# A change to a kernel

A Trainium2 kernel in raw Bass for eight cores. Each change is traced through the code before it is run; then its result is given, and at the end why.

## The inputs

The reference program's inputs, by name, type and shape, before any split over the cores:

~~~text
x: float32 [4, 512, 512]
ctx_1024: float32 [4, 512, 256]
fside_BxSx2_0: float32 [4, 512, 2]
L0_xattn_Wq: float32 [512, 512]
L0_xattn_Wkv: float32 [256, 1024]
L0_xattn_Wout: float32 [512, 512]
L0_xattn_bout: float32 [512]
L0_ffn_w1: float32 [2048, 512]
L0_ffn_w2: float32 [512, 2048]
L0_ffn_gamma: float32 [512]
~~~

## The kernel

This version passes the check below. Parts that the changes do not touch are left out, as marked.

~~~python
from contextlib import ExitStack
import math
import numpy as np
import concourse.bass as bass
# ... lines 5 to 11 stand in the diff
CORES = 8
P = 128
B, N, DIM = 4, 512, 512
CTX = 256
HEADS, HD = 32, 16
HIDDEN = 2048
SHARES = CORES // B
KEYS = N
QUERIES = N // SHARES
SPAN = KEYS + QUERIES
KT, QT = KEYS // P, QUERIES // P
TILES = KT + QT
CH, CCH, HCH = DIM // P, CTX // P, HIDDEN // P
HPC = P // HD
GH = 4
GROUPS = HEADS // GH
SLOTS = GROUPS
# ... lines 29 to 33 left out
PAIRED = 2
OCH = (GROUPS - PAIRED) // 2
W_LOADS = (0, 2048, 4096, 5120, 6144, 8192), (0, 2048, 4096, 6144, 8192)
SUM_PIECE = 1024
# ... lines 38 to 43 stand in the diff
QUARTERS = 4
QUARTER = HIDDEN // QUARTERS
QUANTIZED = ({"vector": (0,), "gpsimd": (1, 2, 3)}, {"vector": (0, 1), "gpsimd": (2, 3)})
SCALE = 1.0 / math.sqrt(HD)
FREQS = [float(np.float32(10000.0) ** np.float32(-i / 4)) for i in range(4)]
ROUND = 12582912.0
# ... lines 50 to 52 left out
LN_EPS = 1e-5
RMS_EPS = 1e-6
class Room:
    def __init__(self, free):
        self.free, self.at = free, 0
    def take(self, *shape):
        size = math.prod(shape)
        piece = self.free[:, self.at:self.at + size]
        self.at += size
        if len(shape) == 1:
            return piece
        names = "abcd"[:len(shape)]
        return piece.rearrange(f"p ({' '.join(names)}) -> p {' '.join(names)}", **dict(zip(names, shape)))
def build(nc, A):
    out_dram = nc.dram_tensor("out_dram", (OCH, 2 * GH, 2, HD, QUERIES), F32, kind="Internal").ap()
    with ExitStack() as ctx:
        sb = lambda name, shape, dt=F32: ctx.enter_context(nc.sbuf_tensor(name, shape, dt))
        ps = lambda name, banks=1: ctx.enter_context(nc.psum_tensor(name, [P, banks * 512], F32))
        sem = nc.alloc_semaphore
        ident = sb("ident", [P, P])
# ... lines 73 to 78 stand in the diff
        shift = sb("shift", [P, PAIRED, P])
        row_picks = sb("row_picks", [P, GH, PAIRED])
        own_rows = sb("own_rows", [P, PAIRED])
        filler = sb("filler", [P, 512], BF16)
        table_warmer = sb("table_warmer", [P, 2])
        wout = sb("wout", [P, OCH, DIM])
        wout_last = sb("wout_last", [P, DIM])
        o_last = sb("o_last", [P, QUERIES])
        inv_last = sb("inv_last", [P, QUERIES])
        q_t = sb("q_t", [P, SLOTS, GH, QUERIES], BF16)
        k_t = sb("k_t", [P, SLOTS, GH, KEYS], BF16)
        v = sb("v", [P, KT, HEADS, 2 * HD])
        weights = sb("weights", [P, KT, GH * QUERIES])
        neg_rows = sb("neg_rows", [P, 2, QUERIES], BF16)
        selector = sb("selector", [P, GH])
        neg_max = sb("neg_max", [P, GROUPS, A_TILES])
        neg_parts = sb("neg_parts", [P, GROUPS, QT, GH, 2], BF16)
        o_sb = sb("o_sb", [P, 2, QUERIES])
        o_t = sb("o_t", [P, OCH, QUERIES])
        sums_t = sb("sums_t", [P, OCH, QUERIES])
        stats = sb("stats", [P, QT, 6])
        mean_var = sb("mean_var", [P, QT, 2])
        var_eps = sb("var_eps", [P, QT])
        rstd = sb("rstd", [P, QT])
        bias = sb("bias", [P, DIM])
        gamma = sb("gamma", [P, DIM])
        h_largest = sb("h_largest", [P, QT, QUARTERS])
        w_sums1 = sb("w_sums1", [P, SUM_PIECES])
        w_sums2 = sb("w_sums2", [P, SUM_PIECES])
# ... lines 108 to 114 stand in the diff
        wv = early.take(CCH, DIM)
        ctx_t = early.take(CCH, KEYS)
        x_t = early.take(CH, QUERIES)
        xn = early.take(QT, DIM)
        junk = early.take(SUM_PIECE // 2).bitcast(BF16)
        table_room = Room(weights[:, :, :].rearrange("p k c -> p (k c)"))
        trig_t = table_room.take(2, SPAN)
        spread_trig = table_room.take(2, TILES, P)
        pos = table_room.take(TILES, 2)
        freqs = table_room.take(4)
        angle = table_room.take(2, TILES, 8)
        turns = table_room.take(2, TILES, 8)
        trig = table_room.take(2, TILES, 8)
        roped = Room(w_raw[:, 1, W_LOADS[1][1]:])
        rot = roped.take(3, SPAN)
        rot_b = roped.take(2, SPAN)
# ... lines 131 to 144 stand in the diff
        norm = late.take(QT)
        biggest = late.take(QT)
        limit = late.take(QT)
        floor = late.take(QT)
        to_int = late.take(QT)
        from_int = late.take(QT)
        h_biggest = late.take(QT)
# ... lines 152 to 158 stand in the diff
        ps_o = ps("ps_o")
        pos_landed, wk_landed, ctx_landed = sem("pos_landed"), sem("wk_landed"), sem("ctx_landed")
        x_landed = [sem(f"x_landed{n}") for n in range(QT)]
        wq_landed, wv_landed, wout_landed, const_landed = sem("wq_landed"), sem("wv_landed"), sem("wout_landed"), sem("const_landed")
        w_landed = [[sem(f"w_landed{m}_{c}") for c in range(len(W_LOADS[m]) - 1)] for m in range(2)]
        pool_step, consts_made, chain = sem("pool_step"), sem("consts_made"), sem("chain")
        angles_done, sines, trig_spread, trig_turned, tables = sem("angles_done"), sem("sines"), sem("trig_spread"), sem("trig_turned"), sem("tables")
        var_done, rstd_done, xn_done, xn_turned, xt_done = sem("var_done"), sem("rstd_done"), sem("xn_done"), sem("xn_turned"), sem("xt_done")
        k_done, q_done, v_done, v_copied = sem("k_done"), sem("q_done"), sem("v_done"), sem("v_copied")
        k_roped, q_roped, added = sem("k_roped"), sem("q_roped"), sem("added")
        first_added, first_high, first_rest = sem("first_added"), sem("first_high"), sem("first_rest")
        first_mid, first_low = sem("first_mid"), sem("first_low")
        high_done, mid_done = sem("high_done"), sem("mid_done")
# ... lines 172 to 179 stand in the diff
        neg_high, neg_ready, neg_turned, neg_copied = sem("neg_high"), sem("neg_ready"), sem("neg_turned"), sem("neg_copied")
        neg_landed = {g: sem(f"neg_landed{g}") for g in range(SPREAD_FROM, GROUPS)}
        b_done, exp_done, pv_done, o_copied = sem("b_done"), sem("exp_done"), sem("pv_done"), sem("o_copied")
        o_stored = [sem(f"o_stored{g}") for g in range(GROUPS)]
        o_landed = [sem(f"o_landed{c}") for c in range(OCH)]
        inverted, scaled, shift_made, sums_moved = sem("inverted"), sem("scaled"), sem("shift_made"), sem("sums_moved")
        inverted_last, scaled_last = sem("inverted_last"), sem("scaled_last")
        paired_masked, outputs_joined = sem("paired_masked"), sem("outputs_joined")
        rows_picked, rows_known = sem("rows_picked"), sem("rows_known")
        bias_added, wo_done, x1_copied, power_ready, powered = sem("bias_added"), sem("wo_done"), sem("x1_copied"), sem("power_ready"), sem("powered")
        centered_done, q_rounded, q_made, q_turned, q_copied = sem("centered_done"), sem("q_rounded"), sem("q_made"), sem("q_turned"), sem("q_copied")
        q_scaled, from_int_made, least_set = sem("q_scaled"), sem("from_int_made"), sem("least_set")
        h_done, gelu_done, h_scaled = sem("h_done"), sem("gelu_done"), sem("h_scaled")
        h_rounded = {engine: sem(f"h_rounded_{engine}") for engine in ("vector", "gpsimd")}
        h_made = [[sem(f"h_made{n}_{part}") for part in range(QUARTERS)] for n in range(QT)]
        h_turned, h_copied = sem("h_turned"), sem("h_copied")
        y_summed, y_done, y_stored = sem("y_summed"), sem("y_done"), sem("y_stored")
        term_rows = lambda term: slice(term, ROWS, TERMS)
        CHUNK_MOVED = 16 * 2 * TERMS
        v_bank = lambda kt: (ps_t, ps_o)[kt % 2]
        h_bank = lambda n, part: (ps_o, ps_t)[part % 2][:, 0:QUARTER // 2] if n == 0 else ps_b[part // 2][:, part % 2 * QUARTER:part % 2 * QUARTER + QUARTER // 2]
        quarters_by = lambda engine, n, part: sum(len(QUANTIZED[m][engine]) for m in range(n)) + QUANTIZED[n][engine].index(part) + 1
        xt_bank = lambda n: (ps_t[:, :], ps_b[1][:, KEYS:KEYS + DIM])[n]
        with nc.Block() as block:
            @block.sync
            def _(sp):
# ... lines 206 to 227 left out
                def load_w(m, c):
                    first, end = W_LOADS[m][c], W_LOADS[m][c + 1]
                    at = P * (m * CH * HIDDEN + first)
                    sp.dma_start(w_raw[:, m, first:end], A["w"][at:at + P * (end - first)].rearrange("(p k) -> p k", p=P)).then_inc(w_landed[m][c], 16)
                def spread_max(g):
                    sp.wait_ge(neg_copied, g + 1)
                    sp.dma_start(q_t[ROWS:ROWS + MROWS, g, :, :],
                                 neg_rows[ROWS:ROWS + MROWS, g % 2, :].unsqueeze(1).broadcast_to([MROWS, GH, QUERIES])).then_inc(neg_landed[g], 16)
                def store_out(g):
                    sp.wait_ge(o_copied, g + 1)
                    sp.dma_start(out_dram[g // 2, GH * (g % 2):GH * (g % 2) + GH].rearrange("h e d t -> (h e d) t"), o_sb[:, g % 2, :]).then_inc(o_stored[g], 16)
# ... lines 239 to 275 left out
                for g in range(1, GROUPS):
# ... lines 277 to 280 left out
                    if g == GROUPS - 5:
                        sp.dma_start(bias[:, :], A["bout"].partition_broadcast(P)).then_inc(const_landed, 16)
# ... lines 283 to 293 left out
            def _(pe):
# ... lines 295 to 315 left out
                def project_v(kt, halves=range(2)):
# ... lines 317 to 321 left out
                    for half in halves:
                        cols = bass.ts(half, DIM // 2)
# ... lines 324 to 351 left out
                def turn_max(g):
# ... lines 353 to 360 left out
                    rows = ps_t[ROWS:ROWS + MROWS, 0:QUERIES // 2].bitcast(BF16)
                    for t in range(QT):
                        tr = pe.transpose(rows[:, bass.ts(t, P)], neg_parts[:, g, t, :, :].rearrange("p h e -> p (h e)"), ident_bf[:, :])
                    tr.then_inc(neg_turned, 1)
                def logits_b(g, kt):
# ... lines 366 to 368 left out
                    if k < 2:
                        pe.wait_ge(k_roped, CH - 1 + k)
                        pe.wait_ge(q_roped, CH - 1 + k)
# ... lines 372 to 382 left out
                    for h in range(GH):
                        mm = pe.matmul(ps_b[k % 2][:, bass.ts(h, QUERIES)], k_t[0:ROWS + MROWS, g % SLOTS, h, bass.ts(kt, P)],
                                       q_t[0:ROWS + MROWS, g % SLOTS, h, :], start=True, stop=True)
                    mm.then_inc(b_done, 1)
                def values(g, kt):
# ... lines 388 to 392 left out
                    pe.wait_ge(exp_done, KT * g + kt + 1)
                    columns = v[:, kt, :, :].rearrange("p h d -> p (h d)")
                    for h in range(GH):
                        at = 2 * HD * (GH * g + h) - (HD if g == GROUPS - 1 else 0)
# ... lines 397 to 409 stand in the diff
                    pe.matmul(ps_t[:, 256 + m:257 + m], ones[:, :], w_sum[:, m:m + 1], start=True, stop=True, skip_group_check=True).then_inc(w_total, 1)
                def add_residual(n):
                    if n == 0:
                        pe.wait_ge(a_taken, A_TILES * GROUPS)
                    pe.wait_ge(bias_added, n + 1)
                    pe.matmul(ps_a[n][:, :], ident[:, :], x_in[:, n, :], start=True, stop=False)
                def project_out(n, c):
                    if n == 0 and c == 0:
                        pe.wait_ge(wout_landed, 32)
                    pe.wait_ge(scaled, c + 1)
                    pe.matmul(ps_a[n][:, :], o_t[:, c, bass.ts(n, P)], wout[:, c, :], start=False, stop=False)
                def project_last(n):
                    pe.wait_ge(scaled_last, n + 1)
                    pe.matmul(ps_a[n][:, :], o_last[:, bass.ts(n, P)], wout_last[:, :], start=False, stop=True).then_inc(wo_done, 1)
                def turn_q(n):
                    pe.wait_ge(q_made, n + 1)
                    rows = (ps_t, ps_o)[n][:, 0:DIM // 2].bitcast(BF16)
                    if n == 0:
                        pe.wait_ge(scaled_last, QT)
                    for c in range(CH):
                        tr = pe.transpose(rows[:, bass.ts(c, P)], q_int[:, n, bass.ts(c, P)], ident_bf[:, :])
# ... lines 431 to 437 stand in the diff
                        pe.wait_ge(gelu_done, QUARTERS * (n - 1) + part + 1)
                    w1 = tern[:, 0, :].rearrange("p (c n) -> p c n", c=CH)
                    for c in range(CH):
                        mm = pe.matmul(ps_b[part // 2][:, bass.ts(part % 2, QUARTER)], q_int_t[:, n, c, :], w1[:, c, bass.ts(part, QUARTER)],
                                       start=(c == 0), stop=(c == CH - 1))
                    mm.then_inc(h_done, 1)
                def turn_h(n, part):
                    pe.wait_ge(h_made[n][part], 1)
                    if n > 0:
                        pe.wait_ge(gelu_done, QUARTERS * QT)
                    elif part < 2:
                        pe.wait_ge(q_copied, QT)
                    else:
                        pe.wait_ge(h_copied, part - 1)
                    rows = h_bank(n, part).bitcast(BF16)
# ... lines 453 to 468 stand in the diff
                    fill(ps_b[1][:, 0:512])
                turn_tables()
                project_k(0)
                for n in range(QT):
# ... lines 473 to 496 left out
                for g in range(GROUPS):
                    for kt in range(KT):
                        if g + 2 < GROUPS:
                            logits_a(g + 2, 2 * kt)
                            logits_a(g + 2, 2 * kt + 1)
                        if kt == 0 and g + 2 < GROUPS:
# ... lines 503 to 511 left out
                        if kt == 0 and g == GROUPS - 2:
                            turn_max(g + 1)
                        ahead = kt == KT - 1 and EARLY <= g and g + 1 < GROUPS
                        if ahead:
                            logits_b(g + 1, 0)
                        if kt > 0:
                            values(g, kt - 1)
                        if kt == KT - 1 and g + 1 < GROUPS and not ahead:
                            logits_b(g + 1, 0)
# ... lines 521 to 532 stand in the diff
                    project_out(1, c)
                project_last(1)
                turn_q(0)
                for part in range(QUARTERS):
                    if part == QUARTERS - 1:
                        turn_q(1)
                    first_layer(0, part)
                for part in range(QUARTERS):
                    if part == QUARTERS - 1:
# ... lines 542 to 557 stand in the diff
                    if c * SUM_PIECE in W_LOADS[0]:
                        act.wait_ge(w_landed[0][W_LOADS[0].index(c * SUM_PIECE)], 16)
                    if c > 0:
                        act.wait_ge(w_summed1, c)
                    act.activation(junk[:, 0:SUM_PIECE], w_raw[:, 0, bass.ts(c, SUM_PIECE)], ACT.Abs, accum_out=w_sums1[:, c:c + 1]).then_inc(w_summed1, 1)
                def sum_second(c):
                    if c * SUM_PIECE in W_LOADS[1]:
                        act.wait_ge(w_landed[1][W_LOADS[1].index(c * SUM_PIECE)], 16)
                    if c == 0:
                        act.wait_ge(w_summed1, SUM_PIECES)
# ... lines 568 to 573 stand in the diff
                def copy_v(kt):
                    act.wait_ge(v_done, kt + 1)
                    act.activation(v[:, kt, :, 0:HD], v_bank(kt)[:, :].rearrange("p (h d) -> p h d", d=HD), ACT.Copy).then_inc(v_copied, 1)
                def first_parts(k, cols, part):
                    act.wait_ge((first_added, first_rest)[part], k + 1)
                    act.activation(parts[:, 0, part, cols], rot[:, 0, cols], ACT.Copy).then_inc((first_high, first_mid)[part], 1)
# ... lines 580 to 587 left out
                def copy_max(g):
                    act.wait_ge(neg_turned, g + 1)
                    rows = ps_t[ROWS:ROWS + MROWS, 0:QUERIES // 2].bitcast(BF16)
                    if g < SPREAD_FROM:
                        act.activation(q_t[ROWS:ROWS + MROWS, g, :, :], rows.unsqueeze(1).broadcast_to([MROWS, GH, QUERIES]), ACT.Copy).then_inc(neg_copied, 1)
# ... lines 593 to 596 left out
                def copy_out(g):
# ... lines 598 to 600 left out
                    act.activation(o_sb[:, g % 2, :], ps_o[:, 0:QUERIES], ACT.Copy).then_inc(o_copied, 1)
                def exponent(g, kt):
                    act.wait_ge(b_done, KT * g + kt + 1)
                    if g == 0 and kt == 0:
                        act.wait_ge(q_roped, CH)
# ... lines 606 to 608 left out
                def copy_q(n):
                    act.wait_ge(q_turned, n + 1)
                    act.activation(q_int_t[:, n, :, :].rearrange("p c t -> p (c t)"), (ps_t, ps_o)[n][:, 0:DIM // 2].bitcast(BF16), ACT.Copy).then_inc(q_copied, 1)
                def gelu(n, part):
                    act.wait_ge(h_done, QUARTERS * n + part + 1)
                    act.wait_ge(from_int_made, n + 1)
                    act.activation(hidden[:, n, bass.ts(part, QUARTER)], ps_b[part // 2][:, bass.ts(part % 2, QUARTER)], ACT.Gelu, scale=from_int[:, n:n + 1]).then_inc(gelu_done, 1)
                def copy_x1(n):
                    act.wait_ge(centered_done, n + 1)
                    act.activation(x1[:, n, :], ps_a[n][:, :], ACT.Copy).then_inc(x1_copied, 1)
                def copy_h(n, part):
                    act.wait_ge(h_turned, QUARTERS * n + part + 1)
                    act.activation(h_int_t[:, n, bass.ts(part, QUARTER // P), :].rearrange("p c t -> p (c t)"), h_bank(n, part).bitcast(BF16), ACT.Copy).then_inc(h_copied, 1)
# ... lines 622 to 632 left out
                for k, cols in ((0, slice(0, KEYS)), (1, slice(KEYS, SPAN))):
                    for part in range(2):
                        first_parts(k, cols, part)
# ... lines 636 to 648 left out
                for slot in range(KT * GROUPS):
# ... lines 650 to 656 left out
                    if kt == (0 if g > 0 else 2) and g + 1 < GROUPS:
# ... lines 658 to 660 left out
                    if slot in SUM1_SLOTS:
                        sum_piece(SUM_PIECES - len(SUM1_SLOTS) + SUM1_SLOTS.index(slot))
                    if slot in SUM2_SLOTS:
                        sum_second(SUM2_SLOTS.index(slot))
# ... lines 665 to 670 stand in the diff
                        copy_x1(part)
                    if part == QUARTERS - 1:
                        copy_q(1)
                    gelu(0, part)
                for part in range(QUARTERS):
                    if part == QUARTERS - 1:
                        copy_h(0, 0)
                    gelu(1, part)
                for part in range(1, QUARTERS):
                    copy_h(0, part)
                for part in range(QUARTERS):
                    copy_h(1, part)
            @block.vector
            def _(dve):
                count = [0]
                def chained(ins):
                    count[0] += 1
                    ins.then_inc(chain, 1)
                    dve.wait_ge(chain, count[0])
                flat = lambda t: t.rearrange("p a t f -> p (a t f)")
                def angles():
                    for i in range(4):
                        fill = dve.memset(freqs[:, i:i + 1], FREQS[i])
                    chained(fill)
                    dve.wait_ge(pos_landed, 16)
                    chained(dve.tensor_tensor(angle[:, 0, :, :].rearrange("p t (a f) -> p t a f", a=2),
                                              pos.unsqueeze(3).broadcast_to([P, TILES, 2, 4]),
                                              freqs.unsqueeze(1).unsqueeze(1).broadcast_to([P, TILES, 2, 4]), ALU.mult))
                    chained(dve.tensor_scalar(angle[:, 1, :, :], angle[:, 0, :, :], math.pi / 2, None, ALU.add))
                    chained(dve.tensor_scalar(flat(turns), flat(angle), 1 / (2 * math.pi), ROUND, ALU.mult, ALU.add))
                    chained(dve.tensor_scalar(flat(turns), flat(turns), ROUND, None, ALU.subtract))
                    chained(dve.scalar_tensor_tensor(flat(angle), flat(turns), -TWO_PI_HI, flat(angle), ALU.mult, ALU.add))
                    chained(dve.scalar_tensor_tensor(flat(angle), flat(turns), -TWO_PI_LO, flat(angle), ALU.mult, ALU.add))
                    dve.tensor_scalar(flat(angle), flat(angle), PI_F32, -PI_F32, ALU.min, ALU.max).then_inc(angles_done, 1)
                def spread_tables():
                    dve.wait_ge(sines, 1)
                    rows = spread_trig.rearrange("p k t (e f h) -> p k t e f h", e=2, h=HPC)
                    for k in range(2):
                        for e in range(2):
                            dve.tensor_scalar(rows[:, k, :, e, :, :], trig[:, k, :, :].unsqueeze(3).broadcast_to([P, TILES, 8, HPC]),
                                              -1.0 if (k, e) == (0, 0) else 1.0, None, ALU.mult).then_inc(trig_spread, 1)
                def layernorm_stats(n):
# ... lines 713 to 715 left out
                    dve.tensor_scalar(var_eps[:, n:n + 1], mean_var[:, n, 1:2], LN_EPS, None, ALU.add).then_inc(var_done, 1)
                def layernorm(n):
                    dve.wait_ge(rstd_done, n + 1)
                    dve.tensor_scalar(xn[:, n, :], x_in[:, n, :], mean_var[:, n, 0:1], rstd[:, n:n + 1], ALU.subtract, ALU.mult).then_inc(xn_done, 1)
                def rotate(c, at, width, source_done, done):
                    u, cols = c % 2, slice(at, at + width)
                    dve.wait_ge(source_done, c + 1)
                    dve.tensor_tensor(rot_of[c][:, cols], ps_b[u][:, cols], trig_t[:, 1, cols], ALU.mult)
                    for e in range(2):
                        to, other = slice(64 * e, 64 * e + 64), slice(64 - 64 * e, 128 - 64 * e)
                        ins = dve.tensor_tensor(rot_b[to, u, cols], ps_b[u][other, cols], trig_t[to, 0, cols], ALU.mult)
# ... lines 727 to 735 left out
                def first_sum(k, cols):
                    dve.wait_ge((k_roped, q_roped)[k], 1)
                    dve.tensor_tensor(rot[:, 0, cols], rot[:, 0, cols], rot_b[:, 0, cols], ALU.add).then_inc(first_added, 1)
                def first_remainder(k, cols):
                    dve.wait_ge(first_high, k + 1)
                    dve.tensor_tensor(rot[:, 0, cols], rot[:, 0, cols], parts[:, 0, 0, cols], ALU.subtract).then_inc(first_rest, 1)
                def first_lowest(k, cols):
                    dve.wait_ge(first_mid, k + 1)
                    dve.tensor_tensor(parts[:, 0, 2, cols], rot[:, 0, cols], parts[:, 0, 1, cols], ALU.subtract).then_inc(first_low, 1)
# ... lines 745 to 758 left out
                def add_sums(m):
                    if m == 0:
                        dve.wait_ge(w_summed1, SUM_PIECES)
                    else:
                        dve.wait_ge(w_summed2, SUM_PIECES)
                    dve.tensor_reduce(w_sum[:, m:m + 1], (w_sums1, w_sums2)[m][:, :], AX.X, ALU.add).then_inc(w_total_in, 1)
                def scale_weights(m):
                    dve.wait_ge(w_total, m + 1)
                    chained(dve.tensor_scalar(w_mean[:, m:m + 1], ps_t[:, 256 + m:257 + m], 1.0 / (DIM * HIDDEN), 1e-5, ALU.mult, ALU.max))
                    dve.reciprocal(w_scale[:, m:m + 1], w_mean[:, m:m + 1]).then_inc(w_scaled, 1)
                def invert(c, t):
                    dve.wait_ge(o_landed[c], 32)
                    dve.reciprocal(sums_t[:, c, bass.ts(t, P)], sums_t[:, c, bass.ts(t, P)]).then_inc(inverted, 1)
                def scale(c):
                    dve.wait_ge(inverted, QT * (c + 1))
                    dve.tensor_tensor(o_t[:, c, :], o_t[:, c, :], sums_t[:, c, :], ALU.mult).then_inc(scaled, 1)
# ... lines 775 to 777 left out
                def mask_paired():
                    dve.wait_ge(o_copied, GROUPS - 1)
                    dve.wait_ge(rows_known, 1)
                    dve.tensor_scalar(o_last[:, :], o_sb[:, (GROUPS - 2) % 2, :], own_rows[:, 0:1], None, ALU.mult).then_inc(paired_masked, 1)
                def join_outputs():
                    dve.wait_ge(o_copied, GROUPS)
                    dve.wait_ge(paired_masked, 1)
# ... lines 785 to 791 stand in the diff
                    dve.tensor_tensor(o_last[:, tokens], o_last[:, tokens], inv_last[:, tokens], ALU.mult).then_inc(scaled_last, 1)
# ... lines 793 to 811 stand in the diff
                        largest = dve.tensor_reduce(h_largest[:, n, part:part + 1], hidden[:, n, bass.ts(part, QUARTER)], AX.X, ALU.max, apply_absolute_value=True)
                    chained(largest)
                    dve.wait_ge(least_set, 1)
                    dve.tensor_reduce(h_biggest[:, n:n + 1], h_largest[:, n, :], AX.X, ALU.max)
                    dve.wait_ge(gelu_done, QUARTERS * (n + 1))
                    chained(dve.tensor_reduce(h_limit[:, n:n + 1], hidden[:, n, bass.ts(QUARTERS - 1, QUARTER)], AX.X, ALU.max, apply_absolute_value=True))
                    chained(dve.tensor_scalar(h_limit[:, n:n + 1], h_limit[:, n:n + 1], h_biggest[:, n:n + 1], 1 / 127.0, ALU.max, ALU.mult))
                    dve.reciprocal(h_inv[:, n:n + 1], h_limit[:, n:n + 1]).then_inc(h_scaled, 1)
                    dve.wait_ge(h_scaled, n + 1)
                    for part in QUANTIZED[n]["vector"]:
                        piece = hidden[:, n, bass.ts(part, QUARTER)]
                        dve.tensor_scalar(piece, piece, h_inv[:, n:n + 1], ROUND, ALU.mult, ALU.add).then_inc(h_rounded["vector"], 1)
                        dve.wait_ge(h_rounded["vector"], quarters_by("vector", n, part))
                        dve.tensor_scalar(h_int[:, n, bass.ts(part, QUARTER)], piece, ROUND, None, ALU.subtract).then_inc(h_made[n][part], 1)
                    chained(dve.tensor_scalar(h_from_int[:, n:n + 1], h_limit[:, n:n + 1], w_mean[:, 1:2], None, ALU.mult))
                def finish(n):
                    dve.wait_ge(y_summed, n + 1)
                    dve.wait_ge(x1_copied, n + 1)
                    dve.scalar_tensor_tensor(y[:, n, :], ps_a[n][:, :], h_from_int[:, n:n + 1], x1[:, n, :], ALU.mult, ALU.add).then_inc(y_done, 1)
                dve.memset(filler[:, :], 0.0).then_inc(filler_made, 1)
                dve.memset(h_largest[:, :, QUARTERS - 1:QUARTERS], 1e-5).then_inc(least_set, 1)
# ... lines 833 to 862 left out
                for g in range(GROUPS):
                    if g == TOTAL_GROUPS[0]:
                        add_sums(0)
                    for n in range(A_TILES):
                        if g + 2 < GROUPS:
# ... lines 868 to 872 left out
                    if g + 2 < GROUPS:
                        split_high(g + 2)
                        split_low(g + 2)
                    if g == GROUPS - 3:
                        for c in range(OCH - 1):
# ... lines 878 to 881 left out
                mask_paired()
                for t in range(QT):
                    invert(OCH - 1, t)
                scale(OCH - 1)
# ... lines 886 to 892 stand in the diff
                    quantize_h(n)
                for n in range(QT):
                    finish(n)
            @block.gpsimd
            def _(pool):
# ... lines 898 to 900 left out
                def add(c):
                    pool.wait_ge(k_roped, c + 1)
                    pool.wait_ge(q_roped, c + 1)
                    pool.tensor_tensor(rot_of[c], rot_of[c], rot_b[:, c % 2, :], ALU.add).then_inc(added, 1)
# ... lines 905 to 907 left out
                def low(c):
                    pool.wait_ge(mid_done, c)
                    pool.tensor_tensor(parts[:, c % 2, 2, :], rot_of[c], parts[:, c % 2, 1, :], ALU.subtract).then_inc(low_done[c], 1)
# ... lines 911 to 919 stand in the diff
                        pool.wait_ge(v_done, KT)
# ... lines 921 to 934 stand in the diff
                    piece = hidden[:, n, bass.ts(part, QUARTER)]
                    pool.tensor_scalar(piece, piece, h_inv[:, n:n + 1], ROUND, ALU.mult, ALU.add).then_inc(h_rounded["gpsimd"], 1)
                    pool.wait_ge(h_rounded["gpsimd"], quarters_by("gpsimd", n, part))
# ... lines 938 to 943 stand in the diff
                pool.wait_ge(consts_made, 1)
                pool.tensor_scalar(ident_bf[:, :], ident[:, :], 1.0, None, ALU.mult).then_inc(consts_made, 1)
                own = selector[:, :]
                pool.memset(own, 1.0).then_inc(selector_made, 1)
# ... lines 948 to 955 left out
                pool.memset(shift[:, :, :], 0.0).then_inc(shift_made, 1)
                pool.wait_ge(shift_made, 1)
                for which, first in ((0, HD), (1, 0)):
                    moves = shift[:, which, :].rearrange("p (h e d) -> p h e d", h=GH, e=2)[:, :, which, :]
# ... lines 960 to 963 left out
                pool.affine_select(out=row_picks[:, :, :], in_=row_picks[:, :, :], compare_op=ALU.is_ge, fill=0.0, base=0,
                                   pattern=[[-2 * HD, GH], [-HD, PAIRED]], channel_multiplier=1).then_inc(rows_picked, 1)
                pool.wait_ge(rows_picked, 2)
                pool.affine_select(out=row_picks[:, :, :], in_=row_picks[:, :, :], compare_op=ALU.is_ge, fill=0.0, base=HD - 1,
                                   pattern=[[2 * HD, GH], [HD, PAIRED]], channel_multiplier=-1).then_inc(rows_picked, 1)
                pool.memset(ones[:, :], 1.0)
                pool.memset(v[:, :, :, HD:2 * HD], 1.0).then_inc(v_ones, 1)
                for c in range(1, CH):
# ... lines 972 to 986 stand in the diff
                        make_h(n, part)
INPUTS = ("x", "ctx_t", "pos", "wq", "wk", "wv", "wout", "wout_last", "bout", "w", "gamma")
def kernel(x, ctx_1024, fside_BxSx2_0, L0_xattn_Wq, L0_xattn_Wkv, L0_xattn_Wout, L0_xattn_bout,
           L0_ffn_w1, L0_ffn_w2, L0_ffn_gamma):
    import concourse.bacc as bacc
    from concourse.bass_utils import run_bass_kernel_spmd
    order = np.arange(DIM).reshape(CH, HPC, 2, 4, 2).transpose(0, 4, 2, 3, 1).reshape(-1)
# ... lines 994 to 997 left out
    last = projection[OCH * P:].reshape(PAIRED, GH, HD, DIM).transpose(1, 0, 2, 3)
    both = [rows(np.asarray(L0_ffn_w1).T, CH).reshape(P, -1), rows(np.asarray(L0_ffn_w2).T, HCH).reshape(P, -1)]
    shared = {
        "wq": rows(np.asarray(L0_xattn_Wq)[:, order], CH),
        "wk": rows(wkv[:, :DIM][:, order], CCH),
        "wv": rows(wkv[:, DIM:], CCH),
        "wout": rows(projection[:OCH * P], OCH),
        "wout_last": np.ascontiguousarray(last).reshape(P, DIM),
# ... lines 1006 to 1011 left out
    for core in range(CORES):
        b, own = core // SHARES, slice(QUERIES * (core % SHARES), QUERIES * (core % SHARES + 1))
        places_of = np.concatenate([places[b], places[b, own]])
        arrays = dict(shared)
        arrays["x"] = np.ascontiguousarray(x[b, own].reshape(QT, P, DIM))
# ... lines 1017 to 1025 left out
~~~

## The check

Each version is built for the chip and then run in the instruction-level simulator with its race detector on. The run must end, and the outputs must be finite and agree with the reference within bounds. A version can fail by a data race, a semaphore race, a deadlock, NaN or inf, wrong values, a read of memory that it has not written, or a refusal by the build. The simulator fills memory that was never written with NaN and refuses most reads of bytes that still belong to an earlier tile.

## Change 1, to the kernel above

~~~diff
--- before.py
+++ after.py
@@ -5,7 +5,6 @@
 from concourse import mybir
 F32 = mybir.dt.float32
 BF16 = mybir.dt.bfloat16
-I8 = mybir.dt.int8
 ALU = mybir.AluOpType
 ACT = mybir.ActivationFunctionType
 AX = mybir.AxisListType
@@ -38,6 +37,8 @@
 SUM_PIECES = CH * HIDDEN // SUM_PIECE
 SUM1_SLOTS, SUM2_SLOTS = (1, 2, 3), (5, 6, 9, 10, 13, 14, 17, 18)
 TOTAL_GROUPS = (1, 5)
+POOL_SECOND = 3
+SIGNED = SUM_PIECES - POOL_SECOND
 EARLY = 4
 SPREAD_FROM = 4
 START_FILLERS = 11
@@ -73,6 +74,7 @@
         ident_bf = sb("ident_bf", [P, P], BF16)
         ones = sb("ones", [P, P])
         minus_half = sb("minus_half", [P, 1])
+        minus_round = sb("minus_round", [P, 1])
         x_in = sb("x_in", [P, QT, DIM])
         w_raw = sb("w_raw", [P, 2, CH * HIDDEN])
         tern = sb("tern", [P, 2, CH * HIDDEN], BF16)
@@ -108,7 +110,6 @@
         w_sum = sb("w_sum", [P, 2])
         w_mean = sb("w_mean", [P, 2])
         w_scale = sb("w_scale", [P, 2])
-        clipped = filler[:, :].bitcast(I8)
         early = Room(tern[:, :, :].rearrange("p m c -> p (m c)").bitcast(F32))
         wq = early.take(CH, DIM)
         wk = early.take(CCH, DIM)
@@ -131,14 +132,6 @@
         parts = roped.take(2 * PARTS * SPAN // 2).bitcast(BF16).rearrange("p (u r t) -> p u r t", u=2, r=PARTS)
         rot_of = [rot[:, (0, 1, 0, 2)[c], :] for c in range(CH)]
         late = Room(w_raw[:, :, :].rearrange("p m c -> p (m c)"))
-        x1 = late.take(QT, DIM)
-        centered = late.take(QT, DIM)
-        hidden = late.take(QT, HIDDEN)
-        y = late.take(QT, DIM)
-        q_int = late.take(QT * DIM // 2).bitcast(BF16).rearrange("p (n c) -> p n c", n=QT)
-        q_int_t = late.take(QT * DIM // 2).bitcast(BF16).rearrange("p (n c t) -> p n c t", n=QT, c=CH)
-        h_int = late.take(QT * HIDDEN // 2).bitcast(BF16).rearrange("p (n c) -> p n c", n=QT)
-        h_int_t = late.take(QT * HIDDEN // 2).bitcast(BF16).rearrange("p (n c t) -> p n c t", n=QT, c=HCH)
         stats3 = late.take(QT, 6)
         mean_var3 = late.take(QT, 2)
         power_in = late.take(QT)
@@ -152,7 +145,14 @@
         h_limit = late.take(QT)
         h_inv = late.take(QT)
         h_from_int = late.take(QT)
-        LATE_PIECES = -(-late.at // SUM_PIECE)
+        x1 = late.take(QT, DIM)
+        centered = late.take(QT, DIM)
+        hidden = late.take(QT, HIDDEN)
+        y = late.take(QT, DIM)
+        q_int = late.take(QT * DIM // 2).bitcast(BF16).rearrange("p (n c) -> p n c", n=QT)
+        q_int_t = late.take(QT * DIM // 2).bitcast(BF16).rearrange("p (n c t) -> p n c t", n=QT, c=CH)
+        h_int = late.take(QT * HIDDEN // 2).bitcast(BF16).rearrange("p (n c) -> p n c", n=QT)
+        h_int_t = late.take(QT * HIDDEN // 2).bitcast(BF16).rearrange("p (n c t) -> p n c t", n=QT, c=HCH)
         ps_a = [ps("ps_a0"), ps("ps_a1")]
         ps_b = [ps("ps_b0", 2), ps("ps_b1", 2)]
         ps_t = ps("ps_t")
@@ -172,8 +172,8 @@
         rest_done, low_done = [[sem(f"{name}{c}") for c in range(CH)] for name in ("rest_done", "low_done")]
         w_summed1, w_summed2, w_total_in, w_total, w_scaled = sem("w_summed1"), sem("w_summed2"), sem("w_total_in"), sem("w_total"), sem("w_scaled")
         filler_made = sem("filler_made")
-        pool_made = sem("pool_made")
-        w_rounded = sem("w_rounded")
+        pieces_whole = sem("pieces_whole")
+        w_rounded, signs_made, cut_made = sem("w_rounded"), sem("signs_made"), sem("cut_made")
         selector_made, first_selector, selectors, v_ones = sem("selector_made"), sem("first_selector"), sem("selectors"), sem("v_ones")
         qk_landed = [sem(f"qk_landed{c}") for c in range(CH)]
         a_done, a_taken = sem("a_done"), sem("a_taken")
@@ -397,13 +397,15 @@
                         mm = pe.matmul(ps_o[bass.ts(h, 32), 0:QUERIES], columns[:, at:at + 2 * HD], weights[:, kt, bass.ts(h, QUERIES)],
                                        start=(kt == 0), stop=(kt == KT - 1), skip_group_check=True)
                     mm.then_inc(pv_done, 1)
-                def move_sums(g):
+                def move_sums(g, tiles):
                     which = g - (GROUPS - PAIRED)
                     if which == 0:
                         pe.wait_ge(shift_made, 1 + PAIRED)
                         pe.wait_ge(neg_copied, GROUPS)
                     pe.wait_ge(o_copied, g + 1)
-                    pe.matmul(ps_t[:, 0:QUERIES], shift[:, which, :], o_sb[:, g % 2, :], start=(which == 0), stop=(which == PAIRED - 1)).then_inc(sums_moved, 1)
+                    for t in tiles:
+                        pe.matmul(ps_t[:, bass.ts(t, P)], shift[:, which, :], o_sb[:, g % 2, bass.ts(t, P)], start=(which == 0), stop=(which == PAIRED - 1),
+                                  skip_group_check=True).then_inc(sums_moved, 1)
                 def sum_weights(m):
                     pe.wait_ge(w_total_in, m + 1)
                     pe.wait_ge(neg_copied, TOTAL_GROUPS[m] + 2)
@@ -431,7 +433,7 @@
                     tr.then_inc(q_turned, 1)
                 def first_layer(n, part):
                     if n == 0 and part == 0:
-                        pe.wait_ge(pool_made, SUM_PIECES)
+                        pe.wait_ge(cut_made, SUM_PIECES)
                         pe.wait_ge(exp_done, KT * GROUPS)
                     pe.wait_ge(q_copied, n + 1)
                     if n > 0:
@@ -453,16 +455,18 @@
                     for c in range(QUARTER // P):
                         tr = pe.transpose(rows[:, bass.ts(c, P)], h_int[:, n, QUARTER * part + P * c:QUARTER * part + P * (c + 1)], ident_bf[:, :])
                     tr.then_inc(h_turned, 1)
-                def second_layer(n, part):
-                    if n == 0 and part == 0:
-                        pe.wait_ge(pool_made, 2 * SUM_PIECES)
-                    if part == 0:
+                def second_layer(n, part, pieces):
+                    if n == 0 and part == 0 and 0 in pieces:
+                        pe.wait_ge(cut_made, SUM_PIECES + POOL_SECOND)
+                        pe.wait_ge(signs_made, SIGNED)
+                    if part == 0 and 0 in pieces:
                         pe.wait_ge(x1_copied, n + 1)
                     pe.wait_ge(h_copied, QUARTERS * n + part + 1)
                     w2 = tern[:, 1, :].rearrange("p (c n) -> p c n", c=HCH)
-                    for c in range(QUARTER // P * part, QUARTER // P * (part + 1)):
+                    for piece in pieces:
+                        c = QUARTER // P * part + piece
                         mm = pe.matmul(ps_a[n][:, :], h_int_t[:, n, c, :], w2[:, c, :], start=(c == 0), stop=(c == HCH - 1))
-                    if part == QUARTERS - 1:
+                    if c == HCH - 1:
                         mm.then_inc(y_summed, 1)
                 pe.wait_ge(filler_made, 1)
                 for _ in range(START_FILLERS):
@@ -521,12 +525,14 @@
                         if g == GROUPS - 2 and kt == 1:
                             add_residual(0)
                         if g == GROUPS - 1 and kt == 1:
-                            move_sums(GROUPS - 2)
+                            move_sums(GROUPS - 2, range(QT))
+                            project_out(0, 0)
+                        if g == GROUPS - 1 and kt == 2:
+                            project_out(0, 1)
                 values(GROUPS - 1, KT - 1)
-                project_out(0, 0)
-                move_sums(GROUPS - 1)
-                for c in range(1, OCH):
-                    project_out(0, c)
+                for t in range(QT):
+                    move_sums(GROUPS - 1, (t,))
+                project_out(0, 2)
                 project_last(0)
                 add_residual(1)
                 for c in range(OCH):
@@ -542,16 +548,12 @@
                         turn_h(0, 0)
                     first_layer(1, part)
                 turn_h(0, 1)
-                for part in range(2):
-                    second_layer(0, part)
-                    turn_h(0, part + 2)
-                second_layer(0, 2)
-                turn_h(1, 0)
-                second_layer(0, 3)
-                for part in range(QUARTERS):
-                    if part + 1 < QUARTERS:
-                        turn_h(1, part + 1)
-                    second_layer(1, part)
+                parts_of = [(n, part) for n in range(QT) for part in range(QUARTERS)]
+                for at, (n, part) in enumerate(parts_of):
+                    second_layer(n, part, range(1))
+                    if 1 < at + 1 < len(parts_of):
+                        turn_h(*parts_of[at + 1])
+                    second_layer(n, part, range(1, QUARTER // P))
             @block.scalar
             def _(act):
                 def sum_piece(c):
@@ -568,6 +570,10 @@
                     else:
                         act.wait_ge(w_summed2, c)
                     act.activation(junk[:, 0:SUM_PIECE], w_raw[:, 1, bass.ts(c, SUM_PIECE)], ACT.Abs, accum_out=w_sums2[:, c:c + 1]).then_inc(w_summed2, 1)
+                def sign_piece(c):
+                    act.wait_ge(w_rounded, SUM_PIECES + c + 1)
+                    cols = bass.ts(c, SUM_PIECE)
+                    act.activation(tern[:, 1, cols], w_raw[:, 1, cols], ACT.Sign, bias=minus_round[:, 0:1]).then_inc(signs_made, 1)
                 def copy_xt(n):
                     act.wait_ge(xn_turned, n + 1)
                     act.activation(x_t[:, :, bass.ts(n, P)], xt_bank(n).rearrange("p (c t) -> p c t", t=P), ACT.Copy).then_inc(xt_done, 1)
@@ -665,6 +671,9 @@
                 copy_out(GROUPS - 1)
                 act.wait_ge(w_scaled, 1)
                 act.activation(table_warmer[:, 1:2], w_mean[:, 0:1], ACT.Gelu)
+                act.wait_ge(pool_step, 3)
+                for c in range(POOL_SECOND, SUM_PIECES):
+                    sign_piece(c)
                 copy_q(0)
                 for part in range(QUARTERS):
                     if part < QT:
@@ -785,7 +794,7 @@
                     dve.scalar_tensor_tensor(o_last[:, :], o_sb[:, (GROUPS - 1) % 2, :], own_rows[:, 1:2], o_last[:, :], ALU.mult, ALU.add).then_inc(outputs_joined, 1)
                 def scale_last(n):
                     tokens = bass.ts(n, P)
-                    dve.wait_ge(sums_moved, PAIRED)
+                    dve.wait_ge(sums_moved, QT + n + 1)
                     dve.reciprocal(inv_last[:, tokens], ps_t[:, tokens]).then_inc(inverted_last, 1)
                     dve.wait_ge(inverted_last, n + 1)
                     dve.wait_ge(outputs_joined, 1)
@@ -793,19 +802,19 @@
                 def normalize(n):
                     dve.wait_ge(wo_done, n + 1)
                     chained(dve.bn_stats(stats3[:, n, :], ps_a[n][:, :]))
-                    chained(dve.bn_aggr(mean_var3[:, n, :], stats3[:, n, :]))
-                    dve.tensor_scalar(power_in[:, n:n + 1], mean_var3[:, n, 1:2], 1.0 + RMS_EPS, RMS_EPS * LN_EPS, ALU.mult, ALU.add).then_inc(power_ready, 1)
+                    dve.bn_aggr(mean_var3[:, n, :], stats3[:, n, :]).then_inc(power_ready, 1)
+                    dve.wait_ge(power_ready, n + 1)
                     dve.scalar_tensor_tensor(centered[:, n, :], ps_a[n][:, :], mean_var3[:, n, 0:1], gamma[:, :], ALU.subtract, ALU.mult).then_inc(centered_done, 1)
                     dve.wait_ge(centered_done, n + 1)
                     chained(dve.tensor_reduce(biggest[:, n:n + 1], centered[:, n, :], AX.X, ALU.max, apply_absolute_value=True))
-                    dve.wait_ge(powered, 2 * n + 2)
+                    dve.wait_ge(powered, 3 * n + 3)
                     chained(dve.tensor_scalar(limit[:, n:n + 1], biggest[:, n:n + 1], floor[:, n:n + 1], 1 / 127.0, ALU.max, ALU.mult))
                     dve.reciprocal(to_int[:, n:n + 1], limit[:, n:n + 1]).then_inc(q_scaled, 1)
-                    dve.tensor_scalar(from_int[:, n:n + 1], limit[:, n:n + 1], norm[:, n:n + 1], w_mean[:, 0:1], ALU.mult, ALU.mult).then_inc(from_int_made, 1)
                     dve.wait_ge(q_scaled, n + 1)
                     dve.tensor_scalar(centered[:, n, :], centered[:, n, :], to_int[:, n:n + 1], ROUND, ALU.mult, ALU.add).then_inc(q_rounded, 1)
                     dve.wait_ge(q_rounded, n + 1)
                     dve.tensor_scalar(q_int[:, n, :], centered[:, n, :], ROUND, None, ALU.subtract).then_inc(q_made, 1)
+                    dve.tensor_scalar(from_int[:, n:n + 1], limit[:, n:n + 1], norm[:, n:n + 1], w_mean[:, 0:1], ALU.mult, ALU.mult).then_inc(from_int_made, 1)
                 def quantize_h(n):
                     for part in range(QUARTERS - 1):
                         dve.wait_ge(gelu_done, QUARTERS * n + part + 1)
@@ -886,7 +895,7 @@
                 join_outputs()
                 for n in range(QT):
                     scale_last(n)
-                dve.wait_ge(pool_made, LATE_PIECES)
+                dve.wait_ge(cut_made, SUM_PIECES + POOL_SECOND)
                 for n in range(QT):
                     normalize(n)
                 for n in range(QT):
@@ -911,9 +920,8 @@
                 def round_piece(m, c):
                     if c == 0:
                         pool.wait_ge(w_scaled, m + 1)
-                    if m + c > 0:
-                        pool.wait_ge(pool_made, SUM_PIECES * m + c)
-                    pool.tensor_scalar(clipped, w_raw[:, m, bass.ts(c, SUM_PIECE)], w_scale[:, m:m + 1], -1.0, ALU.mult, ALU.max).then_inc(w_rounded, 1)
+                    piece = w_raw[:, m, bass.ts(c, SUM_PIECE)]
+                    pool.tensor_scalar(piece, piece, w_scale[:, m:m + 1], ROUND, ALU.mult, ALU.add).then_inc(w_rounded, 1)
                 def whole_piece(m, c):
                     if (m, c) == (0, 0):
                         pool.wait_ge(q_done, CH)
@@ -921,14 +929,20 @@
                     if (m, c) == (1, 0):
                         pool.wait_ge(w_summed2, SUM_PIECES)
                     pool.wait_ge(w_rounded, SUM_PIECES * m + c + 1)
-                    pool.tensor_scalar(tern[:, m, bass.ts(c, SUM_PIECE)], clipped, 1.0, None, ALU.min).then_inc(pool_made, 1)
+                    pool.tensor_scalar(tern[:, m, bass.ts(c, SUM_PIECE)], w_raw[:, m, bass.ts(c, SUM_PIECE)], -ROUND, 1.0, ALU.add, ALU.mult).then_inc(pieces_whole, 1)
+                def cut_piece(m, c):
+                    pool.wait_ge(pieces_whole, SUM_PIECES * m + c + 1)
+                    piece = tern[:, m, bass.ts(c, SUM_PIECE)]
+                    pool.tensor_scalar(piece, piece, 1.0, -1.0, ALU.min, ALU.max).then_inc(cut_made, 1)
                 def add_bias(n):
                     pool.wait_ge(const_landed, 32)
                     pool.tensor_tensor(x_in[:, n, :], x_in[:, n, :], bias[:, :], ALU.add).then_inc(bias_added, 1)
                 def power(n):
                     pool.wait_ge(power_ready, n + 1)
+                    pool.tensor_scalar(power_in[:, n:n + 1], mean_var3[:, n, 1:2], 1.0 + RMS_EPS, RMS_EPS * LN_EPS, ALU.mult, ALU.add).then_inc(powered, 1)
+                    pool.wait_ge(powered, 3 * n + 1)
                     pool.tensor_tensor(norm[:, n:n + 1], power_in[:, n:n + 1], minus_half[:, :], ALU.pow).then_inc(powered, 1)
-                    pool.wait_ge(powered, 2 * n + 1)
+                    pool.wait_ge(powered, 3 * n + 2)
                     pool.tensor_scalar(floor[:, n:n + 1], power_in[:, n:n + 1], norm[:, n:n + 1], 1e-5, ALU.mult, ALU.mult).then_inc(powered, 1)
                 def make_h(n, part):
                     pool.wait_ge(h_scaled, n + 1)
@@ -938,6 +952,7 @@
                     pool.tensor_scalar(h_int[:, n, bass.ts(part, QUARTER)], piece, -ROUND, 1.0, ALU.add, ALU.mult).then_inc(h_made[n][part], 1)
                 pool.memset(minus_half[:, :], -0.5).then_inc(pool_step, 1)
                 pool.memset(ident[:, :], 0.0).then_inc(pool_step, 1)
+                pool.memset(minus_round[:, :], -ROUND).then_inc(pool_step, 1)
                 pool.wait_ge(pool_step, 2)
                 pool.affine_select(out=ident[:, :], in_=ident[:, :], compare_op=ALU.not_equal, fill=1.0, base=0,
                                    pattern=[[-1, P]], channel_multiplier=1).then_inc(consts_made, 1)
@@ -972,15 +987,19 @@
                     add(c)
                     rest(c)
                     low(c)
-                for m in range(2):
-                    for c in range(SUM_PIECES):
-                        round_piece(m, c)
-                        if (m, c) == (1, SUM_PIECES - 1):
-                            power(0)
-                        whole_piece(m, c)
-                    if m == 0:
-                        for n in range(QT):
-                            add_bias(n)
+                for c in range(SUM_PIECES):
+                    round_piece(0, c)
+                    whole_piece(0, c)
+                    cut_piece(0, c)
+                for n in range(QT):
+                    add_bias(n)
+                for c in range(POOL_SECOND):
+                    round_piece(1, c)
+                    whole_piece(1, c)
+                    cut_piece(1, c)
+                for c in range(POOL_SECOND, SUM_PIECES):
+                    round_piece(1, c)
+                power(0)
                 power(1)
                 for n in range(QT):
                     for part in QUANTIZED[n]["gpsimd"]:
~~~

### Trace

1. The diff, in order.
- `I8` and the int8 `clipped` view of `filler` go. `POOL_SECOND = 3`, `SIGNED = 5` and a `[P, 1]` tensor `minus_round` arrive.
- The `late` room over `w_raw` puts its small tensors first and its large ones after. `LATE_PIECES` goes.
- Semaphore `pool_made` goes; `pieces_whole`, `signs_made` and `cut_made` arrive.
- `move_sums` becomes one matmul per 128-token tile in bank `ps_t`, with `skip_group_check=True`. `scale_last` waits for `QT + n + 1`.
- `first_layer` and `second_layer` get new waits. The second layer is split around `turn_h`.
- `project_out(0, 0)` and `(0, 1)` move into the last group.
- ACT gets `sign_piece(3..7)`.
- `normalize` and `power` hand one operation from Vector to Pool; `powered` counts three per tile.
- Pool rounds `w_raw` in place, then makes whole, then cuts in `tern`.
- The `wait_ge(pool_step, 2)` now follows three increments.

2. Constants: QUERIES = 256, QT = 2, KT = 4, CH = 4, HCH = 16, GROUPS = 8, OCH = 3, SUM_PIECES = 8. The SBUF tensor added is one fp32 per partition.

3. Late room. The visible small tensors take about 38 columns, all in piece 0 of half 0. Then x1 ends near 1062, centered 2086, hidden 6182, y 7206, q_int 7718, q_int_t 8230, h_int 10278 and h_int_t 12326. Half 1 starts at 8192, so q_int_t and h_int fall on its pieces 0 to 2, and h_int_t on pieces 2 to 4. Can Vector write late tensors while Pool still reads weights? `dve.wait_ge(cut_made, SUM_PIECES + POOL_SECOND)` is 11, and each cut waited for its `pieces_whole`, so half 0 and pieces 0 to 2 of half 1 have been read. Pieces 3 and 4 are read by ACT in `sign_piece`, and only ACT's later `copy_h` writes there, on a strict FIFO queue and behind a long chain through `gelu_done` and `h_turned`. Closed.

4. Are the signs right? `round_piece` leaves ROUND + integer in `w_raw`. `ACT.Sign` with bias -ROUND sees the integer, and its sign equals the clip to [-1, 1]. The bias is written by the third Pool memset; `act.wait_ge(pool_step, 3)` covers it. `w_rounded >= 8 + c + 1` covers the piece. The `tern` bytes from piece 3 on held x_t, xn and junk; the printed Pool waits on `q_done` and `w_summed2` come before `round_piece(1, 3)`, on which ACT waits. Closed.

5. Can `wait_ge(pool_step, 2)` be met by memsets 1 and 3? Each Q7 core is strict FIFO and an instruction completes when all eight cores are done, so the third cannot complete before the second. Closed.

6. `powered`: tile 0 counts 1, 2, 3 and Vector waits for 3; tile 1 waits for 4, 5 and Vector for 6. `power_ready` comes from `bn_aggr`, so Pool reads a finished `mean_var3`. Pool reaches `power(0)` after the five roundings, which do not wait for Vector's normalize. No cycle.

7. Moved `project_out(0, 0)` waits `scaled >= 1`, and `(0, 1)` waits 2. Both scales are for chunks of groups 0 to 3, which do not depend on the last group. `ps_a[0]` was opened by `add_residual(0)` at g = 6. Closed as far as the printed lines go.

8. Second layer: at = 0 turns nothing, at = 1 turns (0, 2), and at = 6 turns (1, 3). With the two earlier turns that makes 8. `y_summed` fires only when c = 15. `signs_made >= 5` and `cut_made >= 11` precede the first use of half 1. Closed.

9. `move_sums`. At g = 7, kt = 1, `move_sums(6, range(2))` has which = 0, so both matmuls have `start=True`:
- t = 0 writes `ps_t[:, 0:128]` and sets its bits.
- t = 1 writes `ps_t[:, 128:256]`, also with `start=True`.

Both outputs lie in the one bank `ps_t` and cover all four quadrants. Does the second start disturb the first tile? The Trainium skill's PSUM page states that a `first_mm` matmul clears the written bits of the whole 2 KiB bank on the quadrants it writes, whichever columns it touches. So after t = 1 the bits of columns 0 to 127 are clear, although the data is still there.

10. After `values(7, 3)`, `move_sums(7, (0,))` runs with `start=False` on columns 0 to 127. The bits are clear, so it overwrites and the which = 0 sums are lost. `move_sums(7, (1,))` finds its bits set (t = 0 of this round sets only its own columns and clears nothing) and adds correctly. `skip_group_check=True` only silences a check; it does not change the bits. Before the change, one matmul covered both tiles, so there was only one start.

11. What does the lost half hold? `moves = shift[:, which, :]...[:, :, which, :]` selects only the output columns with e = which; the rest of `shift` is the memset 0.0. Thus the which = 1 matmul gives exactly 0 on the e = 0 rows, 64 partitions. `scale_last(0)` executes `dve.reciprocal(inv_last[:, tokens], ps_t[:, tokens])` on these zeros and gets inf. `o_last` times inf is inf or NaN, and `project_last(0)` spreads it through the contraction into `ps_a[0]`. This does not depend on timing.

12. A second fault: `scale_last(0)` waits for `sums_moved >= 3`, which the t = 0 matmul meets. The t = 1 matmul, issued right after, writes the same bank and quadrants while Vector may read columns 0 to 127. The columns are disjoint, but the skill's PSUM page calls any two engines on one bank and quadrant at once a collision. Vector first runs `join_outputs`, gated by the same `o_copied >= 8`, so an actual overlap is possible and not certain.

13. Weighing: the cleared bits make the zero divisor certain on every schedule, and inf appears at the first `reciprocal` of `scale_last`. The bank overlap is a possible earlier report if the detector works by bank. Everything else traced closes. The forecast is a failure by inf, then NaN, arising in `inv_last`.

Verdict before the run: it produces NaN or inf (chance of passing: 6 in 100).

### Result

The version failed with a data race.

~~~text
PsumBankConflict: PSUM bank conflict (core 0): DVE READ(ps_t) and the earlier PE WRITE(ps_t) both use PSUM bank 6, partitions 0-31, and nothing orders them: the earlier instruction is PE instruction #416 and engine DVE is only synchronized with PE instructions through #415.
Prior Instruction I-803 :  PE Matmult wait:S[o_copied]>=8 out=[dt.float32@ps_t_set+128:[[512, 128], [1, 128]]] in=[dt.float32@o_sb_set+384:[[512, 128], [1, 128]], dt.float32@shift_set+128:[[256, 128], [1, 128]]] start_tensor_calc=False stop_tensor_calc=True tile_size=(128, 128) tile_position=(0, 0)  update:S[sums_moved]++1
Current Instruction I-1544 : DVE Reciprocal wait:S[sums_moved]>=3 out=[dt.float32@inv_last_set:[[256, 128], [1, 128]]] in=[dt.float32@ps_t_set:[[512, 128], [1, 128]]]  update:S[inverted_last]++1
~~~

## Trying a fix

Step 12 found it: DVE's `reciprocal`, released at `sums_moved` 3, reads bank 6 while PE #416, writing `ps_t` from column 128, is unordered. `scale_last` must wait for all four counts. Steps 9 to 11 add a fault: only the first tile may carry `start=True`.

~~~diff
--- before.py
+++ after.py
@@ -405,5 +405,5 @@
                     pe.wait_ge(o_copied, g + 1)
                     for t in tiles:
-                        pe.matmul(ps_t[:, bass.ts(t, P)], shift[:, which, :], o_sb[:, g % 2, bass.ts(t, P)], start=(which == 0), stop=(which == PAIRED - 1),
+                        pe.matmul(ps_t[:, bass.ts(t, P)], shift[:, which, :], o_sb[:, g % 2, bass.ts(t, P)], start=(which == 0 and t == 0), stop=(which == PAIRED - 1),
                                   skip_group_check=True).then_inc(sums_moved, 1)
                 def sum_weights(m):
@@ -795,5 +795,5 @@
                 def scale_last(n):
                     tokens = bass.ts(n, P)
-                    dve.wait_ge(sums_moved, QT + n + 1)
+                    dve.wait_ge(sums_moved, PAIRED * QT)
                     dve.reciprocal(inv_last[:, tokens], ps_t[:, tokens]).then_inc(inverted_last, 1)
                     dve.wait_ge(inverted_last, n + 1)
~~~

Two rounds of two matmuls give exactly four increments, so both reciprocals follow every write of the sums, and `turn_q(0)` already waits for `scaled_last`. The single start clears the bank; tile 1 then overwrites, and the second round adds on both tiles. The reliance on cleared bits is a small risk. A later fault in the new weight path or second layer could still be hidden, though the printed waits close there. Chance of passing: 84 in 100.

The patched version passed the check.

The run confirms that the two edits together pass; neither was tested alone, so the lost sums of steps 9 to 11 were never seen in an output, and the patched version was not run on a chip. The patch cures both faults. It gives up releasing the first tile's `reciprocal` after its own matmul; the split matmuls stay, and so does the early `project_out`. Placing the second tile's sums in another free bank, if there is one, would be the other place to mend.

## Why change 1 failed

The deciding rule comes from the message and from the Trainium skill's PSUM page: two engines on one bank and quadrant must be ordered, whatever the columns. Before the change one matmul per group covered `0:QUERIES`, and `wait_ge(sums_moved, PAIRED)` left no write of the sums outstanding. On a chip an actual overlap raises `PSUM_COLLISION` and can give wrong read data.

The trace in hindsight. Step 13 went wrong in ranking. Step 12 had the reported pair exactly, and rightly held an overlap in time to be possible and not certain. Step 13 then demoted the pair to "a possible earlier report if the detector works by bank" and forecast inf. It let the uncertain timing, and the doubt whether banks are compared, decide against the race. The check runs a race detector, which asks only whether an ordering exists, and here none does on any schedule.

The read is also the very `reciprocal` from which step 11 expected inf, so the conflict is met at that instruction, before any product of it. The inf itself was not shown by a run. Steps 9 to 11 follow the skill page on bit clearing and stand as a second fault by that rule, which the patched version lacks, since only the first tile of the first round carries `start=True`.

To carry over. When one PSUM write is split into pieces of the same bank and a reader is released after the first piece, check that the reader on another engine is ordered against every piece in that bank and quadrant: after the pieces that it reads, and before or after each of the others. Check also that no second `start=True` clears the first piece's bits while a later matmul has still to add to that piece.
